# A change to a kernel

A Trainium2 kernel in Tile for eight cores. Each change is traced through the code before it is run; then its result is given, and at the end why.

## The inputs

From the reference program:

~~~python
kernel_name = 'mk_seq_postln_d2_jaxref_r8_37ae21'
~~~

The reference program's inputs, by name, type and shape, before any split over the cores:

~~~text
L0_attn_x: bfloat16 [4, 1024, 128]
L0_attn_t: bfloat16 [512, 128]
L0_ffn_w_shared_in: bfloat16 [128, 256]
L0_ffn_w_shared_out: bfloat16 [128, 128]
L0_ffn_w1_shared: bfloat16 [128, 256]
L0_ffn_w2: bfloat16 [8, 128, 128]
L0_ffn_w_gate: bfloat16 [128, 8]
L0_ffn_gate_bias: bfloat16 [8]
L1_attn_phazor: bfloat16 [128, 2]
L1_attn_phazor_init: bfloat16 [128, 2]
L1_attn_last_conv_re: bfloat16 [128]
L1_attn_last_conv_im: bfloat16 [128]
L1_ffn_w_shared_in: bfloat16 [128, 256]
L1_ffn_w_shared_out: bfloat16 [128, 128]
L1_ffn_w1_shared: bfloat16 [128, 256]
L1_ffn_w2: bfloat16 [8, 128, 128]
L1_ffn_w_gate: bfloat16 [128, 8]
L1_ffn_gate_bias: bfloat16 [8]
~~~

## The kernel

This version passes the check below. Lines that stand in the diff are not repeated here, as marked.

~~~python
import concourse.bass as bass
from concourse import mybir
from concourse.replica_groups import get_dma_mask_from_physical, logical_to_physical_core_id, PhysicalAddress
bf16 = mybir.dt.bfloat16
f16 = mybir.dt.float16
f32 = mybir.dt.float32
Alu = mybir.AluOpType
Act = mybir.ActivationFunctionType
X_AX = mybir.AxisListType.X
SH = ("core_a", "core_b", "hbm")
EPS = 1e-5
def input_shard_spec():
    return {"L0_attn_x": (None, None, SH), "L0_attn_t": (None, SH)}
def kernel(tc, ins, outs):
    from contextlib import ExitStack
    with ExitStack() as st:
        _body(tc, ins, outs, st)
def _body(tc, ins, outs, st):
    nc = tc.nc
    out = outs[0]
    V, A, Gp, PE = nc.vector, nc.scalar, nc.gpsimd, nc.tensor
    cst = st.enter_context(tc.sbuf_pool(name="cst", bufs=1))
    wk = st.enter_context(tc.sbuf_pool(name="wk", bufs=2))
    dr = st.enter_context(tc.tile_pool(name="dr", bufs=1, space=bass.MemoryType.DRAM))
    ps = st.enter_context(tc.psum_pool(name="ps", bufs=1))
    def bank(name, tag, bufs, dt=f32):
# ... lines 27 to 33 stand in the diff
    def warm(dst, n):
        for _ in range(n):
            PE.matmul(dst, ident[:], wsrc, start=True, stop=True)
    st.enter_context(
        tc.manual_schedule(
            engines={mybir.EngineType.PE, mybir.EngineType.Activation, mybir.EngineType.DVE, mybir.EngineType.Pool}
        )
    )
    x_in, t_in = ins["L0_attn_x"], ins["L0_attn_t"]
    X = cst.tile([128, 4, 8, 16], bf16, name="X")
    TT = cst.tile([128, 640, 16], bf16, name="TT")
    tpad = dr.tile([256, 16], bf16, name="tpad")
    zt = cst.tile([128, 16], bf16, name="zt")
    praw = cst.tile([128, 6], bf16, name="praw")
    V.memset(zt[:], 0.0)
    def skew_ap(base, row0, nrows):
        a = base[row0 : row0 + 1, :]
        return bass.AP(a.tensor, a.offset, [[16, 64], [1, nrows * 16]])
    def flat(t):
        return t.rearrange("p u c -> p (u c)")
    W = []
    for L in ("L0_ffn", "L1_ffn"):
        d = {}
        d["win"] = cst.tile([128, 256], bf16, name=L + "win")
        d["w1"] = cst.tile([128, 256], bf16, name=L + "w1")
# ... lines 59 to 64 stand in the diff
        q.dma_start(out=d["wg"][:], in_=ins[L + "_w_gate"][:, :])
        q.dma_start(out=d["w1"][:], in_=ins[L + "_w1_shared"][:, :])
        q.dma_start(out=d["win"][:], in_=ins[L + "_w_shared_in"][:, :])
        q.dma_start(out=d["gb"][:], in_=ins[L + "_gate_bias"][:].unsqueeze(0))
        q.dma_start(out=d["wout"][:], in_=ins[L + "_w_shared_out"][:, :])
    def load_w2(q, L, d):
        q.dma_start(out=d["w2"][:], in_=ins[L + "_w2"][:, :, :].rearrange("e h c -> h e c"))
    scr = cst.tile([128, 1], f32, name="scr")
    A.activation(out=scr[:], in_=zt[:, 0:1], func=Act.Exp)
    nc.sync.dma_start(out=X[:].rearrange("p b i c -> p (b i) c"), in_=x_in[:, :, :].rearrange("b (i j) c -> j (b i) c", j=128))
    nc.scalar.dma_start(out=praw[:, 0:2], in_=ins["L1_attn_phazor"][:, :])
    nc.scalar.dma_start(out=tpad[192:256, :], in_=t_in[0:64, :])
    nc.scalar.dma_start(out=tpad[64:192, :], in_=zt[:])
    nc.scalar.dma_start(out=tpad[0:64, :], in_=t_in[448:512, :])
    for u0, n in ((192, 128), (128, 64), (320, 128), (448, 128)):
        nc.sync.dma_start(out=flat(TT[0:64, u0 : u0 + n, :]), in_=skew_ap(t_in, u0 - 127, n))
    nc.sync.dma_start(out=flat(TT[0:64, 64:128, :]), in_=skew_ap(tpad, 129, 64))
    nc.sync.dma_start(out=flat(TT[0:64, 576:640, :]), in_=skew_ap(tpad, 1, 64))
    load_w2(nc.sync, "L0_ffn", W[0])
    load_small(nc.sync, "L0_ffn", W[0])
    nc.sync.dma_start(out=praw[:, 2:4], in_=ins["L1_attn_phazor_init"][:, :])
    nc.sync.dma_start(out=praw[:, 4:5], in_=ins["L1_attn_last_conv_re"][:].unsqueeze(1))
    nc.sync.dma_start(out=praw[:, 5:6], in_=ins["L1_attn_last_conv_im"][:].unsqueeze(1))
    flip = cst.tile([128, 128], bf16, name="flip")
    identb = cst.tile([128, 128], bf16, name="identb")
    ident = cst.tile([128, 128], f16, name="ident")
    wsrc = X[:].rearrange("p b i c -> p (b i c)")[:, 0:224]
    eps = cst.tile([128, 1], f32, name="eps")
    half = cst.tile([128, 1], f32, name="half")
    mone = cst.tile([128, 1], f32, name="mone")
    nhalf = cst.tile([128, 1], f32, name="nhalf")
    ones = cst.tile([1, 128], bf16, name="ones")
    iota = cst.tile([128, 512], f32, name="iota")
    for t, base, step in ((flip, -127, 1), (identb, 0, -1)):
        Gp.memset(t[:], 0.0)
# ... lines 100 to 105 stand in the diff
    Gp.memset(eps[:], EPS)
    Gp.memset(ones[:], 1.0)
    a2s = cst.tile([128, 8, 64], f16, name="a2s")
    a2d = cst.tile([128, 8, 4, 16], f16, name="a2d")
    Kall = cst.tile([128, 9, 2], f32, name="Kall")
    Ks = cst.tile([128, 2], f32, name="Ks")
    fin = cst.tile([128, 8, 4, 128], bf16, name="fin")
    x4 = fin[:, 0]
    cc = st.enter_context(tc.collective(replica_groups=[list(range(8))], shared_outs=[a2d[:], Kall[:, 1:9, :], fin[:, 1:8]], sems=6))
    s_a2a, s_k, *s_f = cc.sems
    Gp.tensor_copy(ident[:], identb[:])
    Gp.iota(iota[:], pattern=[[1, 512]], base=0, channel_multiplier=0, allow_small_or_imprecise_dtypes=True)
    sel = cst.tile([128, 8, 2], f32, name="sel")
    Gp.memset(sel[:], 0.0)
    Gp.memset(sel[:, 0:8:2, 0:1], 1.0)
    Gp.memset(sel[:, 1:8:2, 1:2], 1.0)
    pf = cst.tile([128, 6], f32, name="pf")
    sm = cst.tile([128, 48], f32, name="sm")
    UB = cst.tile([128, 3, 17], f32, name="UB")
    UA = cst.tile([128, 3, 33], f32, name="UA")
    rt = cst.tile([128, 512], f16, name="rt")
    r511 = cst.tile([128, 1], f32, name="r511")
    tmp = cst.tile([128, 2, 16], f32, name="tmp")
    msel = cst.tile([128, 2], f32, name="msel")
    def col(i, n=1):
        return sm[:, i : i + n]
    def stt(o, a, s, b, op0=Alu.mult, op1=Alu.add):
        return V.scalar_tensor_tensor(out=o, in0=a, scalar=s, in1=b, op0=op0, op1=op1)
    def ts(o, a, s, op=Alu.mult):
        return V.tensor_scalar(out=o, in0=a, scalar1=s, scalar2=None, op0=op)
    def table_head():
        V.tensor_copy(pf[:, 0:2], praw[:, 0:2])
        V.memset(UB[:, 0:3, 0:1], 0.0)
        V.tensor_mul(col(8, 2), pf[:, 0:2], pf[:, 0:2])
        V.memset(UA[:, 0:3, 0:1], 0.0)
        V.tensor_add(col(0), col(8), col(9))
        V.memset(UB[:, 1, 0:1], 1.0)
        V.memset(UA[:, 1, 0:1], 1.0)
        Gp.tensor_tensor(out=col(1), in0=col(0), in1=half[:], op=Alu.pow)
    def table_base1():
        ts(col(3), col(1), -1.0)
        V.reciprocal(col(2), col(1))
        A.activation(out=col(6), in_=col(1), func=Act.Exp, scale=-1.0)
        A.activation(out=rt[:], in_=iota[:], func=Act.Exp, scale=col(3))
        A.activation(out=r511[:], in_=iota[:, 511:512], func=Act.Exp, scale=col(3))
    def table_base2():
        ts(UB[:, 1:3, 1], pf[:, 0:2], col(2))
    def power_step(P, k):
        ts(tmp[:, :, 0:k], P[:, 1:3, 1 : k + 1], P[:, 1, k : k + 1])
        h = (k + 1) // 2
        ts(P[:, 0, k - h + 1 : k + 1], P[:, 2, k - h + 1 : k + 1], -1.0)
        stt(P[:, 1:3, k + 1 : 2 * k + 1], P[:, 0:2, 1 : k + 1], P[:, 2, k : k + 1], tmp[:, :, 0:k])
    tq = cst.tile([128, 2, 2, 16], f32, name="tq")
    def pool_step(k):
        b = [128, 2, k]
        h = k // 2
        Gp.tensor_mul(UA[:, 0, h + 1 : k + 1], UA[:, 2, h + 1 : k + 1], mone[:].to_broadcast([128, k - h]))
# ... lines 163 to 173 stand in the diff
            identb[:],
            X[:, :, :, c0 : c0 + n].rearrange("p b i c -> p (b i) c"),
            start=True,
            stop=False,
            skip_group_check=True,
        )
    def conv_copy(d):
        hi = 128 * d + 128 if d < 4 else 576
        V.tensor_copy(flat(TT[64:128, 128 * d : hi, :]), flat(TT[0:64, 128 * d + 64 : hi + 64, :]))
    def conv_mm(d, last=False, part=(0, 1)):
        for c0, n, pc in (pcs[q] for q in part):
            for c in range(n):
                PE.matmul(
                    pc.rearrange("p (c b i) -> p c b i", c=n, b=4)[:, c, :, d:8],
                    TT[:, 128 * d : 128 + 128 * d, c0 + c],
                    XF[:, :, 0 : 8 - d, c0 + c],
                    start=False,
                    stop=(last and c == n - 1),
                    skip_group_check=True,
                )
    V.memset(TT[0:64, 0:64, :], 0.0)
    V.memset(TT[64:128, 576:640, :], 0.0)
    pid = nc.vector.partition_id()
    V.tensor_copy(msel[:], sel[:, bass.ds(pid, 1), :].rearrange("p a b -> p (a b)"))
    xfv = XF[:].rearrange("p b i c -> p (b i c)")
    A.copy(xfv, pxf[:])
    table_head()
    conv_copy(1)
    conv_mm(1)
    table_base1()
    table_base2()
    conv_copy(2)
    conv_mm(2)
    power_step(UB, 1)
    conv_copy(3)
    conv_mm(3)
    conv_copy(0)
    conv_mm(0)
    power_step(UB, 2)
    conv_copy(4)
    conv_mm(4, True)
    power_step(UB, 4)
    power_step(UB, 8)
    V.tensor_copy(UA[:, 1:3, 1], UB[:, 1:3, 16])
    ts(UB[:, 0, 9:17], UB[:, 2, 9:17], -1.0)
    for k in (1, 2, 4):
        power_step(UA, k)
# ... lines 221 to 226 stand in the diff
    cc.wait_inc(s_a2a, inc, acquire=[a2d[:]])
    A.activation(out=scr[:], in_=eps[:], func=Act.Sqrt)
    for nm in ("w2", "wg", "w1", "win", "gb", "wout"):
        t = W[1][nm]
        Gp.memset(t[:, 0, 0:1] if nm == "w2" else t[:, 0:1], 0.0)
    load_w2(nc.sync, "L1_ffn", W[1])
    load_small(nc.sync, "L1_ffn", W[1])
    CS = cst.tile([128, 2, 512], f16, name="CS")
    PQ = cst.tile([128, 2, 512], f16, name="PQ")
    E = cst.tile([128, 2, 512], f16, name="E")
    M = cst.tile([128, 2, 2, 256], f32, name="M")
    def table_half(h):
        def v(t):
            return t.rearrange("p k (a b) -> p k a b", b=16)
        tk = slice(256 * h, 256 * h + 256)
        ar, ai = (UA[:, k, 16 * h : 16 * h + 16].unsqueeze(2).to_broadcast([128, 16, 16]) for k in (1, 2))
        ops = []
        for k in range(2):
            br, bi = (UB[:, k + q, 0:16].unsqueeze(1).to_broadcast([128, 16, 16]) for q in (1, 0))
            ops += [
                lambda k=k, br=br: Gp.tensor_mul(v(M[:, 0])[:, k], ar, br),
                lambda k=k, bi=bi: Gp.tensor_mul(v(M[:, 1])[:, k], ai, bi),
                lambda k=k: Gp.tensor_add(CS[:, k, tk], M[:, 0, k, :], M[:, 1, k, :]),
            ]
        return ops
    def table_e(k, eng):
        eng.tensor_mul(E[:, k, :], CS[:, k, :], rt[:])
    phr, phim = pf[:, 2:3], pf[:, 3:4]
    Dg = cst.tile([128, 3, 128], f16, name="Dg")
    def table_dg():
        return [lambda k=k, c=c: A.activation(out=Dg[:, k, :], in_=ident[:], func=Act.Copy, scale=c) for k, c in enumerate((phr, phim))]
    def table_pq():
        qs = []
        for k in range(2):
            q = big("pq")
            PE.matmul(q[:], Dg[:, 0, :], CS[:, k, :], start=True, stop=False)
            PE.matmul(q[:], Dg[:, 1 if k else 2, :], CS[:, 1 - k, :], start=False, stop=True)
            qs.append(q)
        return qs
    lam, ll, l512, t512, Ak, Bk = col(12, 3), col(16, 2), col(20, 3), col(24, 3), col(28, 2), col(30, 2)
    KM = cst.tile([128, 2, 2], f32, name="KM")
    KT = cst.tile([128, 2, 3], f32, name="KT")
    def neg(o, a):
        Gp.tensor_mul(o, a, mone[:].to_broadcast([128, o.shape[1]]))
    def cmul(o, p, wr, wi, t):
        ts(col(t, 2), p[:, 1:3], wr)
        stt(o, p[:, 0:2], wi, col(t, 2))
    def pcmul(o, p, wr, wi, t):
        Gp.tensor_mul(col(t, 2), p[:, 1:3], wr.to_broadcast([128, 2]))
        Gp.tensor_mul(col(t + 2, 2), p[:, 0:2], wi.to_broadcast([128, 2]))
        Gp.tensor_add(o, col(t, 2), col(t + 2, 2))
    def table_l():
        Gp.tensor_mul(lam, UB[:, 0:3, 1], col(6).to_broadcast([128, 3]))
        Gp.tensor_mul(t512, UA[:, 0:3, 32], col(6).to_broadcast([128, 3]))
    def table_s():
        pcmul(ll, lam, pf[:, 4:5], pf[:, 5:6], 32)
        Gp.tensor_mul(l512, t512, r511[:].to_broadcast([128, 3]))
        pcmul(Ak, t512, phr, phim, 36)
    def table_k():
        even, odd = msel[:, 0:1], msel[:, 1:2]
        pcmul(Bk, l512, ll[:, 0:1], ll[:, 1:2], 40)
        Gp.tensor_mul(KM[:, 0, 0:2], Ak, even.to_broadcast([128, 2]))
        neg(KM[:, 1, 0:1], KM[:, 0, 1:2])
        Gp.tensor_copy(KM[:, 1, 1:2], KM[:, 0, 0:1])
        neg(ll[:, 1:2], ll[:, 1:2])
        neg(Bk[:, 1:2], Bk[:, 1:2])
        Gp.tensor_mul(KT[:, :, 0], Bk, even.to_broadcast([128, 2]))
# ... lines 294 to 573 stand in the diff
    x2T = cst.tile([128, 512], f16, name="x2T")
# ... lines 575 to 582 stand in the diff
    Gp.tensor_mul(UA[:, 0, 9:17], UA[:, 2, 9:17], mone[:].to_broadcast([128, 8]))
    for u in table_half(0):
        u()
    pool_step(16)
# ... lines 587 to 593 stand in the diff
    def rotate(h, xt):
        tk = slice(256 * h, 256 * h + 256)
        V.tensor_tensor(out=AA[:, :, tk], in0=CS[:, :, tk], in1=xt[:, tk].unsqueeze(1).to_broadcast([128, 2, 256]), op=Alu.mult)
    def scan(h, k):
        tk = slice(256 * h, 256 * h + 256)
        V.tensor_tensor_scan(
            out=G[:, k, tk],
            data0=col(6).to_broadcast([128, 256]),
            data1=AA[:, k, tk],
            initial=(G[:, k, 255:256] if h else 0.0),
            op0=Alu.mult,
            op1=Alu.add,
        )
    def back(h):
        tk = slice(256 * h, 256 * h + 256)
        V.tensor_mul(Y[:, :, tk], G[:, :, tk], PQ[:, :, tk])
    tr2, qs = [], []
    def hook0(q):
        if q == 0:
            for u in ops[1:4]:
                u()
        elif q == 1:
            for u in ops[4:]:
                u()
            Gp.tensor_mul(Dg[:, 2, :], Dg[:, 1, :], mone[:].to_broadcast([128, 128]))
            table_l()
            table_s()
            table_k()
            table_e(0, Gp)
        elif q == 2:
            tr2.extend(tr_tile())
            tr_half(x2, 0, tr2[0])
            qs.extend(table_pq())
        elif q == 3:
            evac(x2T, 0, tr2[0], True)
        elif q == 4:
            rotate(0, x2T)
        else:
# ... lines 632 to 638 stand in the diff
        PE.transpose(pt[:, 128 * i : 128 * i + 128], x2[:, i, :], ident[:])
# ... lines 640 to 656 stand in the diff
    stt(Ks[:], KM[:, :, 1], G[:, 1, 511:512], KT[:, :, 0])
    inc = cc.remote_dma_broadcast_einops(Kall[:, 1:9, :], Ks[:], remote_sem=s_k, repeat="R p f -> S p R f")
    cc.wait_inc(s_k, inc, acquire=[Kall[:, 1:9, :]])
# ... lines 660 to 682 stand in the diff
        rank = arm.logical % 8
        chip = [phys(arm.logical - rank + q) for q in range(8)]
        masks = [get_dma_mask_from_physical(q.phys, chip[0].phys) for q in chip]
        for i in range(4):
            if rank:
                cc.remote_dma(
                    fin[:, rank, i, :],
                    x4[:, i, :],
                    remote_sem=s_f[i],
                    pid=chip[0].pnc,
                    routing_id=chip[0].rid,
                    dma_engine_mask=masks[rank],
                )
            else:
                cc.wait_inc(s_f[i], sum(bin(m).count("1") for m in masks[1:]), acquire=[fin[:, 1:8, i, :]])
                if i % 2:
                    tk = slice(i - 1, i + 1)
                    nc.sync.dma_start(out=ov[:, :, i // 2, :], in_=fin[:, :, tk, :].rearrange("p r i c -> p r (i c)"))
~~~

## The check

Each version is built for the chip and then run in the instruction-level simulator with its race detector on. The run must end, and the outputs must be finite and agree with the reference within bounds. A version can fail by a data race, a semaphore race, a deadlock, NaN or inf, wrong values, a read of memory that it has not written, or a refusal by the build. The simulator fills memory that was never written with NaN and refuses most reads of bytes that still belong to an earlier tile. Tile gives a tile its slot at its first write; tiles of one tag take their slots in the order in which the code first writes them, while other ready work may be reordered; a deadlock over slots is found when the kernel is built. The race detector takes semaphore waits and drains, with what follows from them, as order. Queue order serves between TensorE's matmuls and transposes, except in the row-tile case below; on another engine it does not order a compute instruction's write after an earlier compute instruction's read, whatever the distance. It also counts as data races, when nothing orders them, two engines on one PSUM bank and 32-partition quadrant, reads included; two matmuls from different row tiles of one tiling mode into one bank and quadrant; and two Pool instructions in which different Q7 cores both read or both write the same 16 partitions, the cores being counted from each operand's start partition. A wait on an engine's compute instruction covers its earlier compute instructions. Most reads of SBUF or PSUM bytes last written under another tensor's name are refused, padding included.

## Change 1, to the kernel above

~~~diff
--- before.py
+++ after.py
@@ -27,7 +27,7 @@
         return ps.tile([128, 512], dt, name=name, tag=tag, bufs=bufs)
     def big(name):
         return bank(name, "big", 3)
-    def acc_bank(name):
+    def afsbank(name):
         return bank(name, "acc", 4)
     def tr_bank(name, dt=f32):
         return bank(name, "tr", 1, dt)
@@ -59,6 +59,8 @@
         d["wout"] = cst.tile([128, 128], bf16, name=L + "wout")
         d["w2"] = cst.tile([128, 8, 128], bf16, name=L + "w2")
         d["wg"] = cst.tile([128, 8], bf16, name=L + "wg")
+        d["up"] = cst.tile([128, 512], f16, name=L + "up")
+        d["gate"] = cst.tile([128, 8], f16, name=L + "gate")
         d["gb"] = cst.tile([1, 8], bf16, name=L + "gb")
         W.append(d)
     def load_small(q, L, d):
@@ -100,6 +102,11 @@
         Gp.affine_select(
             out=t[:], in_=t[:], compare_op=Alu.not_equal, fill=1.0, base=base, pattern=[[step, 128]], channel_multiplier=1
         )
+    ctr = cst.tile([128, 128], bf16, name="ctr")
+    Gp.memset(ctr[:], -1.0 / 128)
+    Gp.affine_select(
+        out=ctr[:], in_=ctr[:], compare_op=Alu.not_equal, fill=127.0 / 128, base=0, pattern=[[-1, 128]], channel_multiplier=1
+    )
     Gp.memset(half[:], 0.5)
     Gp.memset(mone[:], -1.0)
     Gp.memset(nhalf[:], -0.5)
@@ -163,11 +170,300 @@
         Gp.tensor_mul(tq[:, 0, :, 0:k], UA[:, 1:3, 1 : k + 1], UA[:, 1, k : k + 1].unsqueeze(1).to_broadcast(b))
         Gp.tensor_mul(tq[:, 1, :, 0:k], UA[:, 0:2, 1 : k + 1], UA[:, 2, k : k + 1].unsqueeze(1).to_broadcast(b))
         Gp.tensor_add(UA[:, 1:3, k + 1 : 2 * k + 1], tq[:, 0, :, 0:k], tq[:, 1, :, 0:k])
+    class Stats:
+        def __init__(self, views):
+            self.views, self.n = views, len(views)
+            self.mv = wk.tile([128, 2, 2], f32, name="mv", tag="mv", bufs=6)
+            self.rs = wk.tile([128, 2], f32, name="rs", tag="rs", bufs=6)
+            self.sd = wk.tile([128, 2], f32, name="sd", tag="sd", bufs=6)
+            self.bs = {}
+        def bn(self, *ids):
+            for i in ids or range(self.n):
+                self.bs[i] = wk.tile([128, 6], f32, name="bs", tag="bs", bufs=8)
+                V.bn_stats(out=self.bs[i][:], in_=self.views[i])
+        def ag(self, *ids):
+            for i in ids or range(self.n):
+                V.bn_aggr(out=self.mv[:, i, :], in_=self.bs[i][:])
+        def pw(self):
+            n = self.n
+            Gp.tensor_add(self.sd[:, 0:n], self.mv[:, 0:n, 1], eps[:].to_broadcast([128, n]))
+            Gp.tensor_tensor(out=self.rs[:, 0:n], in0=self.sd[:, 0:n], in1=nhalf[:].to_broadcast([128, n]), op=Alu.pow)
+        def fin(self):
+            n = self.n
+            A.activation(out=self.sd[:, 0:n], in_=self.mv[:, 0:n, 1], func=Act.Sqrt, bias=eps[:])
+        def rec(self):
+            V.reciprocal(self.rs[:, 0 : self.n], self.sd[:, 0 : self.n])
+        def __getitem__(self, i):
+            if i >= self.n:
+                raise IndexError
+            return self.views[i], self.mv[:, i, 0:1], self.rs[:, i : i + 1]
+    def ln_norm(s, o, on_act=False):
+        v, m, r = s
+        if on_act:
+            nb = wk.tile([128, 1], f32, name="nb", tag="nb", bufs=5)
+            stt(nb[:], m, -1.0, r, op1=Alu.mult)
+            A.activation(out=o, in_=v, func=Act.Identity, scale=r, bias=nb[:])
+        else:
+            V.tensor_scalar(out=o, in0=v, scalar1=m, scalar2=r, op0=Alu.subtract, op1=Alu.mult)
+    def center(w):
+        p, q = big("ctr"), big("ctr")
+        for k, nm in enumerate(("w1", "win")):
+            PE.matmul(p[:, 256 * k : 256 * k + 256], ctr[:], w[nm][:], start=True, stop=True)
+        PE.matmul(q[:, 0:8], ctr[:], w["wg"][:], start=True, stop=True)
+        A.copy(w["up"][:], p[:])
+        A.copy(w["gate"][:], q[:, 0:8])
+    def tr_tile():
+        b = tr_bank("tr")
+        return b[:, 0:256].bitcast(f16), b[:, 288:512]
+    def tr_half(xn, h, pt):
+        for i in (2 * h, 2 * h + 1):
+            PE.transpose(pt[:, 128 * i : 128 * i + 128], xn[:, i, :], ident[:])
+    def evac(xT, h, pt, act=False):
+        tk = slice(256 * h, 256 * h + 256)
+        (A.copy if act else V.tensor_copy)(xT[:, tk], pt[:, tk])
+    def tiles(t):
+        return [t[:, i, :] for i in range(4)]
+    class Ffn:
+        def __init__(self, xn, xT, w):
+            self.xn, self.xT, self.w = xn, xT, w
+            self.hs, self.p, self.g = [], [], []
+            self.acc, self.zs, self.zw = [None] * 4, [[None, None] for _ in range(4)], [[None, None] for _ in range(4)]
+        def up_mm(self, p, h, c):
+            tk = slice(256 * h, 256 * h + 256)
+            for k in range(2):
+                fs = slice(256 * k + c, 256 * k + c + 128)
+                PE.matmul(p[:, 256 * k : 256 * k + 256], self.w["up"][:, fs], self.xT[:, tk], start=True, stop=True)
+        def bias(self):
+            pl = afsbank("pl")[:, 0:16].rearrange("p (i e) -> p i e", e=8)
+            PE.matmul(
+                pl, ones[:], self.w["gb"][:].unsqueeze(1).to_broadcast([1, 2, 8]), start=True, stop=False, skip_group_check=True
+            )
+            return pl
+        def up_a(self, h):
+            pa = big("pa")
+            self.up_mm(pa, h, 0)
+            self.p.append([pa])
+        def silu(self, h):
+            sg = wk.tile([128, 512], f16, name="sg", tag="sg")
+            A.activation(out=sg[:], in_=self.p[h][0][:], func=Act.Silu)
+            self.p[h][0] = sg
+        def logits(self, h, pl):
+            for i in range(2):
+                PE.matmul(
+                    pl[:, i, :],
+                    self.xT[:, 256 * h + 128 * i : 256 * h + 128 * i + 128],
+                    self.w["gate"][:],
+                    start=False,
+                    stop=True,
+                    skip_group_check=True,
+                )
+            self.p[h].append(pl)
+        def up_b(self, h):
+            pb = afsbank("pb")
+            self.up_mm(pb, h, 128)
+            self.p[h].append(pb)
+        def gate(self, h, parts=1):
+            hd = wk.tile([128, 2, 256], f16, name="hd", tag="hd")
+            sg, _, pb = self.p[h]
+            hv, n = hd[:].rearrange("p k t -> p (k t)"), 512 // parts
+            self.hs.append(hd)
+            return [
+                lambda c=c: V.tensor_tensor(out=hv[:, c : c + n], in0=pb[:, c : c + n], in1=sg[:, c : c + n], op=Alu.mult)
+                for c in range(0, 512, n)
+            ]
+        def route(self, h):
+            def g(name, n=8, dt=f32):
+                return wk.tile([128, 2, n], dt, name=name, tag=name, bufs=3)
+            m8, D, Th, dn, Ex, Mk, Wm = (g(n) for n in ("m8", "D", "Th", "dn", "Ex", "Mk", "Wm"))
+            sx, rx, wd = g("sx", 1), g("rx", 1), g("wd", 8, f16)
+            self.g.append(wd)
+            pl, b2 = self.p[h][1], [128, 2, 8]
+            first = [
+                lambda: V.max(out=m8[:, 0, :], in_=pl[:, 0, :]),
+                lambda: V.max(out=m8[:, 1, :], in_=pl[:, 1, :]),
+                lambda: V.tensor_tensor(out=D[:], in0=pl, in1=m8[:, :, 0:1].to_broadcast(b2), op=Alu.subtract),
+                lambda: V.tensor_tensor(out=Mk[:], in0=pl, in1=m8[:, :, 1:2].to_broadcast(b2), op=Alu.is_ge),
+            ]
+            def tanh():
+                A.activation(out=Th[:], in_=D[:], func=Act.Tanh, scale=0.5)
+            second = [
+                lambda: V.tensor_scalar(out=dn[:], in0=Th[:], scalar1=-1.0, scalar2=1.0, op0=Alu.mult, op1=Alu.add),
+                lambda: V.reciprocal(dn[:], dn[:]),
+                lambda: stt(Ex[:], Th[:], 1.0, dn[:], op0=Alu.add, op1=Alu.mult),
+                lambda: V.tensor_reduce(out=sx[:, :, 0], in_=Ex[:], axis=X_AX, op=Alu.add),
+                lambda: V.tensor_tensor(out=Wm[:], in0=Ex[:], in1=Mk[:], op=Alu.mult),
+                lambda: V.reciprocal(rx[:], sx[:]),
+                lambda: V.tensor_tensor(out=wd[:], in0=Wm[:], in1=rx[:].to_broadcast(b2), op=Alu.mult),
+            ]
+            return first, tanh, second
+        def down_mm(self, i, k):
+            h, j = divmod(i, 2)
+            z = big("z")
+            PE.matmul(
+                z[:], self.hs[h][:, 0, 128 * j : 128 * j + 128], self.w["w2"][:, 4 * k : 4 * k + 4, :], start=True, stop=True
+            )
+            self.zs[i][k] = z
+        def down_ev(self, i, k):
+            zs = wk.tile([128, 128, 4], bf16, name="zs", tag="zs", bufs=8)
+            A.copy(zs[:].rearrange("p c e -> p e c"), self.zs[i][k][:].rearrange("p (e c) -> p e c", e=4))
+            self.zs[i][k] = zs[:]
+        def down(self, i, k):
+            self.down_mm(i, k)
+            self.down_ev(i, k)
+        def weigh(self, i, k, eng=V):
+            zw = wk.tile([128, 128, 4], bf16, name="zw", tag="zw", bufs=8)
+            wd = self.g[i // 2][:, i % 2, 4 * k : 4 * k + 4]
+            eng.tensor_tensor(
+                out=zw[:], in0=self.zs[i][k], in1=wd.unsqueeze(1).to_broadcast([128, 128, 4]), op=Alu.mult
+            )
+            self.zw[i][k] = zw
+        def sum_head(self, i):
+            h, j = divmod(i, 2)
+            a = self.acc[i] = afsbank("acc")[:, 0:128]
+            PE.matmul(a, self.hs[h][:, 1, 128 * j : 128 * j + 128], self.w["wout"][:], start=True, stop=False)
+            PE.matmul(a, ident[:], self.xn[:, i, :], start=False, stop=False)
+        def sum_exp(self, i, ks=(0, 1)):
+            for k in ks:
+                for e in range(4):
+                    PE.matmul(self.acc[i], ident[:], self.zw[i][k][:, :, e], start=False, stop=(k == 1 and e == 3))
+    def zip_emit(a, b):
+        a, b = list(a), list(b)
+        while a or b:
+            for q in (a, b):
+                if q:
+                    q.pop(0)()
+    def ffn_mid(f, raw, xT, views, tr, norm, nwarm=0, side=()):
+        pt = tr
+        plA = f.bias()
+        dg = wk.tile([128, 4, 128], f16, name="dg", tag="dg")
+        a, b = Stats(views[0:2]), Stats(views[2:4])
+        def diag(i):
+            ts(dg[:, i, :], ident[:], (a, b)[i // 2].rs[:, i % 2 : i % 2 + 1])
+        def turn(i):
+            PE.matmul(pt[:, 128 * i : 128 * i + 128], raw[i], dg[:, i, :], start=True, stop=True)
+        a.bn()
+        a.ag()
+        a.fin()
+        b.bn()
+        a.rec()
+        b.ag()
+        b.fin()
+        A.activation(out=scr[:], in_=eps[:], func=Act.Silu)
+        diag(0)
+        diag(1)
+        turn(0)
+        turn(1)
+        if nwarm:
+            warm(big("wm")[:, 0:224], nwarm)
+        b.rec()
+        diag(2)
+        evac(xT, 0, pt)
+        diag(3)
+        f.stat = [a[0], a[1], b[0], b[1]]
+        norm(0)
+        f.up_a(0)
+        f.silu(0)
+        for u in side[:1]:
+            u()
+        turn(2)
+        turn(3)
+        f.logits(0, plA)
+        evac(xT, 1, pt)
+        f.up_b(0)
+        plB = f.bias()
+        f.up_a(1)
+        f.logits(1, plB)
+        f.up_b(1)
+        ra, ta, sa = f.route(0)
+        rb, tb, sb = f.route(1)
+        for u in ra:
+            u()
+        ta()
+        f.silu(1)
+        for u in side[1:]:
+            u()
+        ga = f.gate(0, 2)
+        ga[0]()
+        sa[0]()
+        ga[1]()
+        f.down(0, 0)
+        zip_emit(sa[1:], rb)
+        f.down(0, 1)
+        tb()
+        f.gate(1)[0]()
+        f.down(1, 0)
+        f.sum_head(0)
+        f.sum_head(1)
+        f.down(1, 1)
+        f.down(2, 0)
+        f.down_mm(2, 1)
+        return sb
+    def ffn_back(f, sb, xo, act2, norm, hook):
+        w = f.weigh
+        st4 = [None] * 4
+        def stats(i):
+            st4[i] = Stats([f.acc[i]])
+            return st4[i]
+        sb[0]()
+        w(0, 0)
+        w(0, 1)
+        hook(0)
+        f.down_mm(3, 0)
+        f.sum_exp(0)
+        f.down_mm(3, 1)
+        w(1, 0)
+        f.sum_exp(1, (0,))
+        sb[1]()
+        w(1, 1)
+        f.sum_exp(1, (1,))
+        sb[2]()
+        norm(1)
+        f.sum_head(2)
+        stats(0).bn()
+        sb[3]()
+        sb[4]()
+        st4[0].ag()
+        sb[5]()
+        st4[0].pw()
+        norm(2)
+        f.sum_head(3)
+        stats(1).bn()
+        sb[6]()
+        st4[1].ag()
+        st4[1].pw()
+        f.down_ev(2, 1)
+        f.down_ev(3, 0)
+        f.down_ev(3, 1)
+        A.activation(out=scr[:], in_=eps[:], func=Act.Sqrt)
+        w(2, 0)
+        w(2, 1)
+        f.sum_exp(2)
+        w(3, 0)
+        f.sum_exp(3, (0,))
+        ln_norm(st4[0][0], xo[0], True)
+        ln_norm(st4[1][0], xo[1], True)
+        hook(1)
+        w(3, 1)
+        f.sum_exp(3, (1,))
+        hook(2)
+        stats(2).bn()
+        st4[2].ag()
+        st4[2].fin()
+        stats(3).bn()
+        hook(3)
+        st4[2].rec()
+        st4[3].ag()
+        st4[3].fin()
+        ln_norm(st4[2][0], xo[2], act2)
+        hook(4)
+        st4[3].rec()
+        ln_norm(st4[3][0], xo[3])
+        hook(5)
     XF = cst.tile([128, 4, 8, 16], bf16, name="XF")
     pxf = tr_bank("pxf")
     PE.matmul(pxf[:], flip[:], X[:].rearrange("p b i c -> p b (i c)"), start=True, stop=True)
     CA = 10
-    pcs = [(c0, n, acc_bank("pc")[:, 0 : 32 * n]) for c0, n in ((0, CA), (CA, 16 - CA))]
+    pcs = [(c0, n, afsbank("pc")[:, 0 : 32 * n]) for c0, n in ((0, CA), (CA, 16 - CA))]
     for c0, n, pc in pcs:
         PE.matmul(
             pc.rearrange("p (c f) -> p f c", c=n),
@@ -221,6 +517,7 @@
     a2v = a2s[:].rearrange("p h (i c) -> p (h i) c", c=16)
     for c0, n, pc in pcs:
         A.copy(a2v[:, :, c0 : c0 + n], pc.rearrange("p (c f) -> p f c", c=n))
+    center(W[0])
     inc = cc.remote_dma_broadcast_einops(
         a2d[:].rearrange("p q i c -> p q (i c)"), a2s[:], remote_sem=s_a2a, rearrange="R p S f -> S p R f"
     )
@@ -294,280 +591,6 @@
         Gp.tensor_mul(KT[:, :, 1], ll, odd.to_broadcast([128, 2]))
         Gp.tensor_add(KT[:, :, 2], KT[:, :, 0], KT[:, :, 1])
         Gp.tensor_copy(Kall[:, 0, :], ll)
-    class Stats:
-        def __init__(self, views):
-            self.views, self.n = views, len(views)
-            self.mv = wk.tile([128, 2, 2], f32, name="mv", tag="mv", bufs=6)
-            self.rs = wk.tile([128, 2], f32, name="rs", tag="rs", bufs=6)
-            self.sd = wk.tile([128, 2], f32, name="sd", tag="sd", bufs=6)
-            self.bs = {}
-        def bn(self, *ids):
-            for i in ids or range(self.n):
-                self.bs[i] = wk.tile([128, 6], f32, name="bs", tag="bs", bufs=8)
-                V.bn_stats(out=self.bs[i][:], in_=self.views[i])
-        def ag(self, *ids):
-            for i in ids or range(self.n):
-                V.bn_aggr(out=self.mv[:, i, :], in_=self.bs[i][:])
-        def pw(self):
-            n = self.n
-            Gp.tensor_add(self.sd[:, 0:n], self.mv[:, 0:n, 1], eps[:].to_broadcast([128, n]))
-            Gp.tensor_tensor(out=self.rs[:, 0:n], in0=self.sd[:, 0:n], in1=nhalf[:].to_broadcast([128, n]), op=Alu.pow)
-        def fin(self):
-            n = self.n
-            A.activation(out=self.sd[:, 0:n], in_=self.mv[:, 0:n, 1], func=Act.Sqrt, bias=eps[:])
-        def rec(self):
-            V.reciprocal(self.rs[:, 0 : self.n], self.sd[:, 0 : self.n])
-        def __getitem__(self, i):
-            if i >= self.n:
-                raise IndexError
-            return self.views[i], self.mv[:, i, 0:1], self.rs[:, i : i + 1]
-    def ln_half(views, xn, mid):
-        a, b = Stats(views[0:2]), Stats(views[2:4])
-        a.bn()
-        a.ag()
-        a.fin()
-        b.bn()
-        a.rec()
-        b.ag()
-        b.fin()
-        for i in range(2):
-            ln_norm(a[i], xn[:, i, :])
-        b.rec()
-        A.activation(out=scr[:], in_=eps[:], func=Act.Silu)
-        ln_norm(b[0], xn[:, 2, :])
-        mid()
-        ln_norm(b[1], xn[:, 3, :])
-    def ln_norm(s, o, on_act=False):
-        v, m, r = s
-        if on_act:
-            nb = wk.tile([128, 1], f32, name="nb", tag="nb", bufs=5)
-            stt(nb[:], m, -1.0, r, op1=Alu.mult)
-            A.activation(out=o, in_=v, func=Act.Identity, scale=r, bias=nb[:])
-        else:
-            V.tensor_scalar(out=o, in0=v, scalar1=m, scalar2=r, op0=Alu.subtract, op1=Alu.mult)
-    def tr_tile():
-        b = tr_bank("tr")
-        return b[:, 0:256].bitcast(f16), b[:, 288:512]
-    def tr_half(xn, h, pt):
-        for i in (2 * h, 2 * h + 1):
-            PE.transpose(pt[:, 128 * i : 128 * i + 128], xn[:, i, :], ident[:])
-    def evac(xT, h, pt, act=False):
-        tk = slice(256 * h, 256 * h + 256)
-        (A.copy if act else V.tensor_copy)(xT[:, tk], pt[:, tk])
-    def tiles(t):
-        return [t[:, i, :] for i in range(4)]
-    class Ffn:
-        def __init__(self, xn, xT, w):
-            self.xn, self.xT, self.w = xn, xT, w
-            self.hs, self.p, self.g = [], [], []
-            self.acc, self.zs, self.zw = [None] * 4, [[None, None] for _ in range(4)], [[None, None] for _ in range(4)]
-        def up_mm(self, p, h, c):
-            tk = slice(256 * h, 256 * h + 256)
-            for k, nm in enumerate(("w1", "win")):
-                PE.matmul(p[:, 256 * k : 256 * k + 256], self.w[nm][:, c : c + 128], self.xT[:, tk], start=True, stop=True)
-        def bias(self):
-            pl = acc_bank("pl")[:, 0:16].rearrange("p (i e) -> p i e", e=8)
-            PE.matmul(
-                pl, ones[:], self.w["gb"][:].unsqueeze(1).to_broadcast([1, 2, 8]), start=True, stop=False, skip_group_check=True
-            )
-            return pl
-        def up_a(self, h):
-            pa = big("pa")
-            self.up_mm(pa, h, 0)
-            self.p.append([pa])
-        def silu(self, h):
-            sg = wk.tile([128, 512], f16, name="sg", tag="sg")
-            A.activation(out=sg[:], in_=self.p[h][0][:], func=Act.Silu)
-            self.p[h][0] = sg
-        def logits(self, h, pl):
-            for i in range(2):
-                PE.matmul(
-                    pl[:, i, :],
-                    self.xT[:, 256 * h + 128 * i : 256 * h + 128 * i + 128],
-                    self.w["wg"][:],
-                    start=False,
-                    stop=True,
-                    skip_group_check=True,
-                )
-            self.p[h].append(pl)
-        def up_b(self, h):
-            pb = acc_bank("pb")
-            self.up_mm(pb, h, 128)
-            self.p[h].append(pb)
-        def gate(self, h, parts=1):
-            hd = wk.tile([128, 2, 256], f16, name="hd", tag="hd")
-            sg, _, pb = self.p[h]
-            hv, n = hd[:].rearrange("p k t -> p (k t)"), 512 // parts
-            self.hs.append(hd)
-            return [
-                lambda c=c: V.tensor_tensor(out=hv[:, c : c + n], in0=pb[:, c : c + n], in1=sg[:, c : c + n], op=Alu.mult)
-                for c in range(0, 512, n)
-            ]
-        def route(self, h):
-            def g(name, n=8, dt=f32):
-                return wk.tile([128, 2, n], dt, name=name, tag=name, bufs=3)
-            m8, D, Th, dn, Ex, Mk, Wm = (g(n) for n in ("m8", "D", "Th", "dn", "Ex", "Mk", "Wm"))
-            sx, rx, wd = g("sx", 1), g("rx", 1), g("wd", 8, f16)
-            self.g.append(wd)
-            pl, b2 = self.p[h][1], [128, 2, 8]
-            first = [
-                lambda: V.max(out=m8[:, 0, :], in_=pl[:, 0, :]),
-                lambda: V.max(out=m8[:, 1, :], in_=pl[:, 1, :]),
-                lambda: V.tensor_tensor(out=D[:], in0=pl, in1=m8[:, :, 0:1].to_broadcast(b2), op=Alu.subtract),
-                lambda: V.tensor_tensor(out=Mk[:], in0=pl, in1=m8[:, :, 1:2].to_broadcast(b2), op=Alu.is_ge),
-            ]
-            def tanh():
-                A.activation(out=Th[:], in_=D[:], func=Act.Tanh, scale=0.5)
-            second = [
-                lambda: V.tensor_scalar(out=dn[:], in0=Th[:], scalar1=-1.0, scalar2=1.0, op0=Alu.mult, op1=Alu.add),
-                lambda: V.reciprocal(dn[:], dn[:]),
-                lambda: stt(Ex[:], Th[:], 1.0, dn[:], op0=Alu.add, op1=Alu.mult),
-                lambda: V.tensor_reduce(out=sx[:, :, 0], in_=Ex[:], axis=X_AX, op=Alu.add),
-                lambda: V.tensor_tensor(out=Wm[:], in0=Ex[:], in1=Mk[:], op=Alu.mult),
-                lambda: V.reciprocal(rx[:], sx[:]),
-                lambda: V.tensor_tensor(out=wd[:], in0=Wm[:], in1=rx[:].to_broadcast(b2), op=Alu.mult),
-            ]
-            return first, tanh, second
-        def down_mm(self, i, k):
-            h, j = divmod(i, 2)
-            z = big("z")
-            PE.matmul(
-                z[:], self.hs[h][:, 0, 128 * j : 128 * j + 128], self.w["w2"][:, 4 * k : 4 * k + 4, :], start=True, stop=True
-            )
-            self.zs[i][k] = z
-        def down_ev(self, i, k):
-            zs = wk.tile([128, 128, 4], bf16, name="zs", tag="zs", bufs=8)
-            A.copy(zs[:].rearrange("p c e -> p e c"), self.zs[i][k][:].rearrange("p (e c) -> p e c", e=4))
-            self.zs[i][k] = zs[:]
-        def down(self, i, k):
-            self.down_mm(i, k)
-            self.down_ev(i, k)
-        def weigh(self, i, k, eng=V):
-            zw = wk.tile([128, 128, 4], bf16, name="zw", tag="zw", bufs=8)
-            wd = self.g[i // 2][:, i % 2, 4 * k : 4 * k + 4]
-            eng.tensor_tensor(
-                out=zw[:], in0=self.zs[i][k], in1=wd.unsqueeze(1).to_broadcast([128, 128, 4]), op=Alu.mult
-            )
-            self.zw[i][k] = zw
-        def sum_head(self, i):
-            h, j = divmod(i, 2)
-            a = self.acc[i] = acc_bank("acc")[:, 0:128]
-            PE.matmul(a, self.hs[h][:, 1, 128 * j : 128 * j + 128], self.w["wout"][:], start=True, stop=False)
-            PE.matmul(a, ident[:], self.xn[:, i, :], start=False, stop=False)
-        def sum_exp(self, i, ks=(0, 1)):
-            for k in ks:
-                for e in range(4):
-                    PE.matmul(self.acc[i], ident[:], self.zw[i][k][:, :, e], start=False, stop=(k == 1 and e == 3))
-    def zip_emit(a, b):
-        a, b = list(a), list(b)
-        while a or b:
-            for q in (a, b):
-                if q:
-                    q.pop(0)()
-    def ffn_mid(f, xn, xT, views, tr, nwarm=0, side=()):
-        pt, wr = tr
-        plA = f.bias()
-        def half0():
-            tr_half(xn, 0, pt)
-            if nwarm:
-                warm(big("wm")[:, 0:224], nwarm)
-            evac(xT, 0, pt)
-        ln_half(views, xn, half0)
-        f.up_a(0)
-        f.silu(0)
-        for u in side[:1]:
-            u()
-        tr_half(xn, 1, pt)
-        f.logits(0, plA)
-        evac(xT, 1, pt)
-        f.up_b(0)
-        plB = f.bias()
-        f.up_a(1)
-        f.logits(1, plB)
-        f.up_b(1)
-        ra, ta, sa = f.route(0)
-        rb, tb, sb = f.route(1)
-        for u in ra:
-            u()
-        ta()
-        f.silu(1)
-        for u in side[1:]:
-            u()
-        ga = f.gate(0, 2)
-        ga[0]()
-        sa[0]()
-        ga[1]()
-        f.down(0, 0)
-        zip_emit(sa[1:], rb)
-        f.down(0, 1)
-        tb()
-        f.gate(1)[0]()
-        f.down(1, 0)
-        f.sum_head(0)
-        f.sum_head(1)
-        f.down(1, 1)
-        f.down(2, 0)
-        f.down_mm(2, 1)
-        return sb
-    def ffn_back(f, sb, xo, act2, hook):
-        w = f.weigh
-        st4 = [None] * 4
-        def stats(i):
-            st4[i] = Stats([f.acc[i]])
-            return st4[i]
-        sb[0]()
-        w(0, 0)
-        w(0, 1)
-        hook(0)
-        f.down_mm(3, 0)
-        f.sum_exp(0)
-        f.down_mm(3, 1)
-        w(1, 0)
-        f.sum_exp(1, (0,))
-        sb[1]()
-        w(1, 1)
-        f.sum_exp(1, (1,))
-        f.sum_head(2)
-        f.sum_head(3)
-        sb[2]()
-        stats(0).bn()
-        sb[3]()
-        sb[4]()
-        st4[0].ag()
-        sb[5]()
-        st4[0].pw()
-        stats(1).bn()
-        sb[6]()
-        st4[1].ag()
-        st4[1].pw()
-        f.down_ev(2, 1)
-        f.down_ev(3, 0)
-        f.down_ev(3, 1)
-        A.activation(out=scr[:], in_=eps[:], func=Act.Sqrt)
-        w(2, 0)
-        w(2, 1)
-        f.sum_exp(2)
-        w(3, 0)
-        f.sum_exp(3, (0,))
-        ln_norm(st4[0][0], xo[0], True)
-        ln_norm(st4[1][0], xo[1], True)
-        hook(1)
-        w(3, 1)
-        f.sum_exp(3, (1,))
-        hook(2)
-        stats(2).bn()
-        st4[2].ag()
-        st4[2].fin()
-        stats(3).bn()
-        hook(3)
-        st4[2].rec()
-        st4[3].ag()
-        st4[3].fin()
-        ln_norm(st4[2][0], xo[2], act2)
-        hook(4)
-        st4[3].rec()
-        ln_norm(st4[3][0], xo[3])
-        hook(5)
     x1 = cst.tile([128, 4, 128], f16, name="x1")
     x1T = cst.tile([128, 512], f16, name="x1T")
     x2 = cst.tile([128, 4, 128], f16, name="x2")
@@ -575,8 +598,8 @@
     def q3(t):
         return t.rearrange("p (q c) -> p q c", c=16)
     a2v = [a2d[:, :, i, :] for i in range(4)]
-    tr = tr_tile()
-    warm(tr[1], 17)
+    tr = tr_bank("turn")
+    warm(tr[:, 0:224], 17)
     f = Ffn(x1, x1T, W[0])
     pool_step(8)
     Gp.tensor_copy(pf[:, 2:6], praw[:, 2:6])
@@ -587,7 +610,14 @@
     Gp.tensor_mul(UA[:, 0, 17:33], UA[:, 2, 17:33], mone[:].to_broadcast([128, 16]))
     ops = table_half(1)
     ops[0]()
-    sb = ffn_mid(f, x1, x1T, a2v, tr, 2, table_dg())
+    def norm0(q):
+        for i in ((0, 1), (2,), (3,))[q]:
+            ln_norm(f.stat[i], x1[:, i, :])
+    raw0 = cst.tile([128, 4, 128], f16, name="raw0")
+    for h in range(2):
+        tk = slice(2 * h, 2 * h + 2)
+        A.copy(raw0[:, tk, :].rearrange("p i (q c) -> p i q c", c=16), a2d[:, :, tk, :].rearrange("p q i c -> p i q c"))
+    sb = ffn_mid(f, tiles(raw0), x1T, a2v, tr, norm0, 2, table_dg())
     AA = cst.tile([128, 2, 512], f16, name="AA")
     G = cst.tile([128, 2, 512], f16, name="G")
     Y = cst.tile([128, 2, 512], f16, name="Y")
@@ -632,7 +662,7 @@
             for k, t in enumerate(qs):
                 A.copy(PQ[:, k, :], t[:])
             scan(0, 0)
-    ffn_back(f, sb, tiles(x2), True, hook0)
+    ffn_back(f, sb, tiles(x2), True, norm0, hook0)
     pt, wr = tr2
     warm(wr, 2)
     for i in (2, 3):
@@ -640,17 +670,18 @@
     rotate(1, pt)
     evac(x2T, 1, pt, True)
     scan(0, 1)
-    acc3 = [acc_bank("l1acc")[:, 0:128] for i in range(4)]
+    acc3 = [afsbank("l1acc")[:, 0:128] for i in range(4)]
     def tv(t, i):
         h, j = divmod(i, 2)
         return t[:, 256 * h + j : 256 * h + 256 : 2]
-    def acc_y(h):
+    def afsy(h):
         for i in (2 * h, 2 * h + 1):
             for k in range(2):
                 PE.matmul(acc3[i], tv(Y[:, k, :], i), ident[:], start=False, stop=False)
     for i, a in enumerate(acc3):
         PE.matmul(a, tv(x2T, i), ident[:], start=True, stop=False)
-    warm(wr, 13)
+    center(W[1])
+    warm(wr, 10)
     scan(1, 0)
     scan(1, 1)
     stt(KT[:, :, 0], KM[:, :, 0], G[:, 0, 511:512], KT[:, :, 2])
@@ -660,23 +691,29 @@
     back(0)
     back(1)
     table_e(1, V)
-    acc_y(0)
-    acc_y(1)
-    warm(wr, 2)
+    afsy(0)
+    afsy(1)
     dK = cst.tile([128, 2, 128], f16, name="dK")
     for k in range(2):
         ts(dK[:, k, :], ident[:], Kall[:, bass.ds(pid, 1), k])
     x3 = cst.tile([128, 4, 128], f16, name="x3")
+    raw = cst.tile([128, 4, 128], f16, name="raw")
     x3T = cst.tile([128, 512], f16, name="x3T")
-    tr = tr_tile()
+    tr = tr_bank("turn")
     for i, a in enumerate(acc3):
         for k in range(2):
             PE.matmul(a, tv(E[:, k, :], i), dK[:, k, :], start=False, stop=(k == 1))
-    warm(tr[1], 12)
+        A.copy(raw[:, i, :], a)
+    warm(tr[:, 0:224], 12)
     f = Ffn(x3, x3T, W[1])
-    sb = ffn_mid(f, x3, x3T, acc3, tr, 4)
+    def norm1(q):
+        if q == 0:
+            for i in range(4):
+                _, m, rs = f.stat[i]
+                Gp.tensor_scalar(out=x3[:, i, :], in0=raw[:, i, :], scalar1=m, scalar2=rs, op0=Alu.subtract, op1=Alu.mult)
+    sb = ffn_mid(f, tiles(raw), x3T, acc3, tr, norm1, 4)
     ov = out[:, :, :].rearrange("b s c -> (b s c)").rearrange("(r h p f) -> p r h f", r=8, h=2, p=128)
-    ffn_back(f, sb, tiles(x4), False, lambda q: None)
+    ffn_back(f, sb, tiles(x4), False, norm1, lambda q: None)
     def phys(k):
         return PhysicalAddress.from_phys(logical_to_physical_core_id(k))
     for arm in tc.SwitchCoreId([mybir.EngineType.Pool, mybir.EngineType.SP], n=128):
~~~

### Trace

1. Hunks in order.
 - `acc_bank` becomes `afsbank`, with the same tag "acc" and 4 banks.
 - Each `W` entry gains `up` [128,512] f16 and `gate` [128,8] f16. A constant `ctr` [128,128] bf16 is filled on Pool.
 - `Stats`, `Ffn` and the helpers move up. `center` is new and takes two "big" banks. `up_mm` and `logits` read `up` and `gate`. `ln_half` goes.
 - `ffn_mid` turns raw tiles by matmul with a diagonal `dg` (tag "dg", 2 slots). `ffn_back` takes `norm` and moves `sum_head`.
 - `center(W[0])` and `center(W[1])` are called. `tr_bank("turn")` replaces `tr_tile()` for the mid stages. `raw0`, `raw`, `norm0` and `norm1` are new. Warm counts change, and `acc_y` becomes `afsy`.

2. Renames. The callers of the old name were `pcs`, `bias`, `up_b`, `sum_head` and `acc3`, and all five now say `afsbank`. `afsy` is defined and called twice. The moved classes use `wk`, `eps`, `nhalf`, `ones`, `ident`, `scr` and `warm`, all bound before their first call. `ln_half` had one caller, and it was replaced.

3. Is the mathematics the same? `ctr` holds -1/128, with 127/128 on the diagonal through `not_equal`, base 0, pattern [[-1,128]], the form that builds `identb`. Both constants are exact in bf16. It is symmetric, so `PE.matmul(p, ctr, w1)` gives w minus its column means over the channels. `turn` computes raw[i].T @ dg[i], that is raw[t,c]*rs[t] placed at [c,t]. Then up.T @ xT equals w.T applied to (raw-mean)*rs, and the logits follow likewise. In `up`, k=0 is w1 at 0:256 and k=1 is win at 256:512. `fs` = 256k+c with c 0 or 128 picks the old slices.

4. Do the weights exist when centred? W[0]'s w1, win and wg arrive by `load_small` on sync before `center(W[0])`. `ctr` is filled on Pool much earlier. W[1]'s loads are written before `center(W[1])`. Tile adds the waits for DMA to PE. `gate` takes all 8 columns of `q[:, 0:8]`, and `up` takes the 512 written columns. Nothing unwritten is read.

5. Two start=True matmuls into one bank of `p`: does the second harm the first? The Trainium skill's PSUM page says a first matmul clears bits over the bank but keeps data. The first result is a finished single matmul, so its data stays.

6. "Big" slots, 3 banks. The L0 order is ctr p (0), ctr q (1), wm (2), pa0 (0), pa1 (1), then the eight z. pa0 needs `A.copy(w["up"])`, which Act issues before any mid work. The last z, index 7, needs the release of index 4, z(2,0), whose `down_ev` is emitted in `ffn_mid`. Then come two pq, copied by hook 5 on Act, and ctr p, q for W[1]. Their waits are on Act copies already emitted, and those copies depend only on earlier PE work. No cycle.

7. "Acc" slots, 4 banks. L0: pc, pc, plA, pb0, plB (reuses pc0), pb1 (pc1), acc0 (plA), acc1 (pb0), acc2 (plB), acc3 (pb1). acc2 waits for `rb`, emitted in `zip_emit`; acc3's slot waits for `gate(1)`. Both are emitted in mid. In L1, plA takes the slot of `acc3[0]`, whose readers are now `A.copy(raw)` and `bn_stats`. Neither waits for later PE work, so the bias matmul is reached.

8. "Tr", 1 bank. pxf, then turn (L0), then tr2 in hook 2, then turn (L1). L0's last use is `evac(xT, 1, pt)`, before hook 2. For L1, tr2's last uses are `rotate(1, pt)`, `evac(x2T, 1...)` and `warm(wr, 10)`, all emitted before `warm(tr[:, 0:224], 12)`. The old `warm(wr, 2)` is gone and nothing later touches `wr`. The evacuation reads columns 0:256 and 256:512, written by turns 0-1 and 2-3.

9. Bank conflicts. `A.copy(raw[:, i, :], a)` and `V.bn_stats` both read acc3[i]: can they overlap? Two engines on one bank and quadrant collide even when both read. Tile, however, serialises any two engines on one bank within a tensor, so the pair is ordered. The same tracking separates `evac(xT, 0, pt)` from `turn(2)`.

10. Order in `ffn_mid`. DVE: a.bn, a.ag, b.bn, a.rec, b.ag, diag 0, diag 1, b.rec, diag 2, evac 0, diag 3, norm. PE: turn 0, turn 1, warm, up_a(0), turn 2, turn 3. evac 0 needs turns 0-1, which need diag 0-1, earlier on DVE. turn 3 needs diag 3, which waits for nothing later. `b.rec` precedes diag 2. Act: a.fin, b.fin, then Silu. Acyclic.

11. Order in `ffn_back`. `sum_head(2)` reads x1[:,2], written by `norm(1)` on DVE. Before `norm(1)` DVE runs sb[0..2] and four weighs, needing zs, the `Th` that Act's `tb()` writes in `ffn_mid`, and earlier PE. `stats(0).bn` needs `sum_exp(0)`, ahead of `sum_head(2)` on PE. `sum_head(3)` reads x1[:,3] after `norm(2)`; before it DVE needs the same. `stats(1).bn` needs `sum_exp(1)`, also ahead. `sum_head(0)` and `sum_head(1)` read x1 tiles written by `norm0(0)`.

12. Do L0's `b` statistics survive until `norm(2)`? Tags mv, rs and sd have 6 slots: a, b, st0, st1 live then, st2 and st3 next, total 6. L1's `a` then reuses slot 0 after its readers. `bs` uses 8 across one layer. Fine.

13. `norm1(0)` runs `Gp.tensor_scalar` on `raw` (SBUF f16) with two f32 [128,1] scalars into x3. No PSUM operand reaches Pool, and start partitions agree. All four x3 tiles are written before L1's `sum_head`. `f` in `norm0` and `norm1` resolves to the current Ffn, since L0's back ends before rebinding.

14. `raw0` copy: [128,2,8,16] on both sides, behind the `acquire=[a2d[:]]`. `norm0` late reads of a2d meet no new writer. The added SBUF is about 7.3 KiB: up 2 KiB, raw and raw0 2 KiB, dg 2 KiB, the rest small. The visible tiles sum far below the limit.

15. Precision. `dg`, `up`, `gate` and raw rounding are f16, near 5e-4 relative. The uncentred operand loses little unless the mean dwarfs the deviation. A near tie in top-2 could flip, as f16 activations already allowed.

16. Weighing: no certain fault appears. The riskiest new access is the pair of Act and DVE reads of `acc3`, closed by Tile's bank tracking. Rounding in routing is the remaining doubt, and the builder's acceptance of the Pool `tensor_scalar` a lesser one. The forecast is a pass.

Verdict before the run: it passes the check (chance of passing: 83 in 100).

### Result

The version passed the check.

## Why change 1 passed

A near version read memory that it had not written, or went out of bounds:

~~~text
concourse.bass_interp.WorkerFailure: Worker process crashed during simulation: 1 (exit code 1), 2 (exit code 1), 3 (exit code 1), 4 (exit code 1), 5 (exit code 1), 6 (exit code 1), 7 (exit code 1), 8 (exit code 1)
Worker 1 raised RuntimeError: Attempt to read data for sbuf tensor x1_367 (id: 60) accessed memory that's uninitialized
(The other workers' errors are in this exception's `raised`, and on stderr.)
~~~

From that version to this one:

~~~diff
--- before.py
+++ after.py
@@ -417,8 +417,7 @@
         w(1, 1)
         f.sum_exp(1, (1,))
-        f.sum_head(2)
-        f.sum_head(3)
         sb[2]()
         norm(1)
+        f.sum_head(2)
         stats(0).bn()
         sb[3]()
@@ -428,4 +427,5 @@
         st4[0].pw()
         norm(2)
+        f.sum_head(3)
         stats(1).bn()
         sb[6]()
~~~

The easiest break is the residual matmul in `sum_head`, `PE.matmul(a, ident[:], self.xn[:, i, :], ...)`. Before the change, `ln_half` filled all four tiles of `x1` inside `ffn_mid`. Now `norm0` fills them in three parts: `((0, 1), (2,), (3,))[q]`. `norm(0)` runs in `ffn_mid`, while `norm(1)` and `norm(2)` run inside `ffn_back`. The old `sum_head` position would therefore read tiles 2 and 3 too early.

This version emits `norm(1)` before `f.sum_head(2)` and `norm(2)` before `f.sum_head(3)`, so Tile records each write before the read.

The near version had `f.sum_head(2)` and `f.sum_head(3)` straight after `f.sum_exp(1, (1,))`, ahead of both norms. Its run stopped on `x1_367`, "accessed memory that's uninitialized". The message names the tensor but no instruction; the read in `f.sum_head(2)`, the first of the two, is the likely one.

The rule comes from the code and the message: Tile draws a dependency only on a write already emitted, and the simulator refuses an ordinary matmul's read of unwritten bytes. The move closes no loop, since before these norms DVE needs only the weighs, `sb` steps and, for the `stats(0).bn` ahead of `norm(2)`, `sum_exp(0)`, and their PE work precedes the corresponding `sum_head`.

On a chip. No chip run of this version is shown, and a pass in the simulator leaves that open.

The trace in hindsight. Step 11 decided it: it names who writes `x1[:,2]` and `x1[:,3]` and finds both ahead of their `sum_head`, and checks that DVE can reach them.

Step 14 is false at "about 7.3 KiB": two `up` tiles take 2048 B per partition, `raw` and `raw0` 2048, two `dg` slots 2048, `ctr` 256 and two `gate` tiles, each padded to 32, 64, so 6464 B, about 6.3 KiB.

Step 8 is loose at "The old `warm(wr, 2)` is gone": only the one after the `acc_y` calls went; the one after `pt, wr = tr2` remains, and it is earlier, so the slot argument holds.

Step 12 is false at "a, b, st0, st1 live then": `stats(1)` is called only after `norm(2)`, so st1 does not exist yet there; the total of six is right.

The pass settles, for the simulator, step 16's doubts on routing rounding and on the Pool `tensor_scalar`.

To carry over. When a change splits a producer of a tile into parts emitted later, check for each part that every reader of those slices, here the residual matmul, is emitted after it.
